# A change to a kernel

A Trainium2 kernel in raw Bass. Each change is traced through the code before it is run; then its result is given, and at the end why.

## The inputs

From the reference program:

~~~python
kernel_name = 'mk_flamingo_gated_d1_seqx_r8_191c3a'
~~~

The reference program's inputs, by name, type and shape:

~~~text
x: float32 [64, 128, 128]
ctx_1024: float32 [64, 77, 128]
g_xattn: float32 [1]
g_ffn: float32 [1]
L0_xattn_wq: float32 [128, 128]
L0_xattn_wk: float32 [128, 128]
L0_xattn_wv: float32 [128, 128]
L0_ffn_Wr: float32 [128, 8]
L0_ffn_br: float32 [8]
L0_ffn_W1: float32 [8, 128, 256]
L0_ffn_b1: float32 [8, 256]
L0_ffn_W2: float32 [8, 256, 128]
L0_ffn_b2: float32 [8, 128]
~~~

## The kernel

This version passes the check below. Parts that the changes do not touch are left out, as marked.

~~~python
from contextlib import ExitStack
import concourse.bass as bass
from concourse import mybir
ALU = mybir.AluOpType
ACT = mybir.ActivationFunctionType
AXIS_X = mybir.AxisListType.X
F32 = mybir.dt.float32
BF16 = mybir.dt.bfloat16
U32 = mybir.dt.uint32
I32 = mybir.dt.int32
EPS = 1e-5
CHUNKS = (12, 12, 12, 12, 8)
DENSE = 8
MAX_LAG = 8
SCORE_LAG = 13
OUT_LAG = 14
ROUTER_LAG = 20
def upper(ap):
    return ap.bitcast(BF16).rearrange("p (n t) -> p n t", t=2)[:, :, 1]
def clip(n, top):
    return max(0, min(n, top))
def flamingo_kernel(nc, x, ctx_t, g_xattn, g_ffn, w_att_t, w_router, b_router, w1, b1, w2, b2, out):
    B, S, D = x.shape
    NG, _, KEYS4 = ctx_t.shape
    NB = B // NG
    KEYS = KEYS4 // NB
    HEADS, DEPTH = 16, D // 16
    PER = 4
    HG = HEADS // PER
    ROWS = 128 // PER
    E = w_router.shape[1]
    HID = w1.shape[1] // E
    HC = HID // 128
    VW = DEPTH + 1
    WIDE = NB * S
    SCALE = 1.0 / float(DEPTH) ** 0.5
    assert S == 128 and D == 128 and NB == 4 and E == 8
    NC = len(CHUNKS)
    SEQ0 = [sum(CHUNKS[:c]) for c in range(NC)]
    QUADS = [(2 * n + 8) // 4 for n in CHUNKS]
    TILES = [4 * q for q in QUADS]
    QUAD0 = [sum(QUADS[:c]) for c in range(NC)]
    NQ = sum(QUADS)
    NMAX, TMAX = max(CHUNKS), max(TILES)
    SB, G0 = sum(CHUNKS), sum(CHUNKS) // NB
    assert SB + DENSE == B and all(n % NB == 0 for n in CHUNKS) and DENSE == 2 * NB
    CHUNK_OF = [c for c, n in enumerate(CHUNKS + (DENSE,)) for _ in range(n)]
    SEQ0.append(SB)
    CHUNK_OF_QUAD = [c for c in range(NC) for _ in range(QUADS[c])]
    LAST_ATT = B + OUT_LAG
    ROUTED = [SEQ0[c] + CHUNKS[c] - NB + ROUTER_LAG for c in range(NC)]
    RANKED = [t + 2 for t in ROUTED]
    PLACED = [t + 5 for t in ROUTED]
    SCATTER_AT, QUAD_AT, ADD_AT = [], [], []
    t = 0
    while len(ADD_AT) < SB:
        late = t >= LAST_ATT
        for _ in range(2):
            last = QUAD0[CHUNK_OF[len(ADD_AT)]] + QUADS[CHUNK_OF[len(ADD_AT)]] - 1 if len(ADD_AT) < SB else NQ
            if len(SCATTER_AT) < SB and PLACED[CHUNK_OF[len(SCATTER_AT)]] < t:
                SCATTER_AT.append(t)
            elif len(QUAD_AT) > last and QUAD_AT[last] + 3 <= t:
                ADD_AT.append(t)
        if len(QUAD_AT) < NQ and t not in RANKED:
            c = CHUNK_OF_QUAD[len(QUAD_AT)]
            whole = SEQ0[c] + CHUNKS[c]
            if len(SCATTER_AT) >= whole and SCATTER_AT[whole - 1] + (2 if late else 4) <= t:
                QUAD_AT.append(t)
        t += 1
    GATHERED = [ADD_AT[b // NB * NB + NB - 1] for b in range(SB)]
    SUM_AT = [GATHERED[b] + (2 if GATHERED[b] >= LAST_ATT else 4 + b % NB // 2) for b in range(SB)]
    assert SUM_AT == sorted(SUM_AT)
    GATED_ALL = B - NB + ROUTER_LAG
    DENSE_AT = []
    t = GATED_ALL + 1
    while len(DENSE_AT) < DENSE // NB * E:
        DENSE_AT.append(t)
        t += 2 if t < QUAD_AT[-1] else 1
    STORE_AT = [SUM_AT[NB * g + NB - 1] + 2 for g in range(G0)] + [DENSE_AT[E - 1] + 2, DENSE_AT[2 * E - 1] + 2]
    SLOTS = max(STORE_AT) + 1
    with ExitStack() as stack:
        def sb(name, shape, dt=F32):
            return stack.enter_context(nc.sbuf_tensor(name, shape, dt))
        def sem(name):
            return stack.enter_context(nc.semaphore(name))
        ident = sb("ident", [128, 128])
        ident_b = sb("ident_b", [128, 128], BF16)
        w_att = sb("w_att", [128, 3 * D])
        wq_sb, wk_sb, wv_sb = w_att[:, 0:D], w_att[:, D:2 * D], w_att[:, 2 * D:3 * D]
        w1_sb = sb("w1_sb", [128, E * HID])
        w1_lo = sb("w1_lo", [128, E * HID], BF16)
        w2_sb = sb("w2_sb", [128, E * HC * D])
        wr_sb = sb("wr_sb", [128, E])
        br_sb = sb("br_sb", [128, E])
        b1_cols = sb("b1_cols", [128, E * HC])
        b2_split = sb("b2_split", [96, E * HID], BF16)
        ones_b = sb("ones_b", [96, 128], BF16)
        gates_in = sb("gates_in", [128, 2])
        tanh_g = sb("tanh_g", [128, 2])
        power = sb("power", [128, NB])
        zeros_b = sb("zeros_b", [128, WIDE], BF16)
        ones_k = sb("ones_k", [2 * PER, HG * KEYS4], BF16)
        ones_sq = sb("ones_sq", [128, 128], BF16)
        before_b = sb("before_b", [128, 128], BF16)
        countdown = sb("countdown", [128, E])
        upto = sb("upto", [128, E, E])
        upto_one = sb("upto_one", [128, E, E])
        tile_rows = sb("tile_rows", [128, NMAX])
        tile_no = sb("tile_no", [128, TMAX])
        xs_all = sb("xs_all", [128, B, D])
        ctx_in = [sb(f"ctx_in{i}", [128, KEYS4]) for i in range(2)]
        stats1 = sb("stats1", [128, 6])
        mv1 = [sb(f"mv1_{i}", [128, NB, 2]) for i in range(2)]
        ve1 = [sb(f"ve1_{i}", [128, NB]) for i in range(2)]
        rstd1 = [sb(f"rstd1_{i}", [128, NB]) for i in range(2)]
        xn1 = sb("xn1", [128, NB, D])
        xT1 = sb("xT1", [128, WIDE])
        q_hl = [sb(f"q_hl{i}", [128, 2, WIDE], BF16) for i in range(2)]
        k_hl = [sb(f"k_hl{i}", [128, 2, KEYS4], BF16) for i in range(2)]
        v_cols = [sb(f"v_cols{i}", [KEYS, NB, HEADS, VW]) for i in range(3)]
        q_st = [sb(f"q_st{i}", [128, HG, WIDE], BF16) for i in range(3)]
        k_st = [sb(f"k_st{i}", [128, HG, NB, PER, KEYS], BF16) for i in range(3)]
        neg_max = sb("neg_max", [128, 2, PER, HG, NB // 2])
        nm_hl = sb("nm_hl", [128, PER, 2, HG * NB // 2], BF16)
        nmT = sb("nmT", [128 // 2, S], BF16)
        probs = [sb(f"probs{h}", [KEYS, PER * S]) for h in range(HG)]
        oT = sb("oT", [128, HG * S])
        o_rden = sb("o_rden", [128, HEADS])
        o_norm = sb("o_norm", [128, HEADS, DEPTH])
        stats2 = sb("stats2", [128, 6])
        mv2 = [sb(f"mv2_{i}", [128, NB, 2]) for i in range(2)]
        ve2 = [sb(f"ve2_{i}", [128, NB]) for i in range(2)]
        rstd2 = [sb(f"rstd2_{i}", [128, NB]) for i in range(2)]
        xn2 = sb("xn2", [128, NB, D])
        xT2 = sb("xT2", [128, WIDE])
        rows = [sb(f"rows{i}", [128, NMAX, 2 * D], BF16) for i in range(2)]
        logits = sb("logits", [128, NMAX, E])
        best = [sb(f"best{k}", [128, NMAX]) for k in range(2)]
        is_best = [sb(f"is_best{k}", [128, NMAX, E]) for k in range(2)]
        ranked = [sb(f"ranked{k}", [128, NMAX, E]) for k in range(2)]
        rank_no = [sb(f"rank_no{k}", [128, NMAX]) for k in range(2)]
        chosen = [sb(f"chosen{k}", [128, NMAX, E]) for k in range(2)]
        masked = sb("masked", [128, NMAX, E])
        both = sb("both", [128, NMAX + 1, E], BF16)
        gap = sb("gap", [128, NMAX])
        gap_exp = sb("gap_exp", [128, NMAX])
        gap_one = sb("gap_one", [128, NMAX])
        gap_inv = sb("gap_inv", [128, NMAX])
        gate = [[sb(f"gate{k}_{i}", [128, NMAX]) for i in range(5)] for k in range(2)]
        gate_all = sb("gate_all", [128, DENSE, E])
        more_rows = sb("more_rows", [128, E, NMAX])
        n_tiles = sb("n_tiles", [128, E])
        tile_end_parts = sb("tile_end_parts", [128, E, E])
        tile_end = sb("tile_end", [128, E])
        row0 = sb("row0", [128, E])
        place = sb("place", [128, NMAX, E])
        placed = [sb(f"placed{k}", [128, NMAX, E]) for k in range(2)]
        at_f = [sb(f"at_f{k}", [128, NMAX]) for k in range(2)]
        at = [[sb(f"at{k}_{i}", [128, NMAX], U32) for i in range(4)] for k in range(2)]
        past = sb("past", [128, TMAX, E])
        past_sum = sb("past_sum", [128, TMAX])
        tile_w = [sb(f"tile_w{i}", [128, TMAX], I32) for i in range(2)]
        tile_b = [sb(f"tile_b{i}", [128, TMAX], I32) for i in range(2)]
        xsT = [sb(f"xsT{i}", [128, 2, 512], BF16) for i in range(3)]
        hidden = sb("hidden", [128, 4, 2, HC, 128])
        ys = [sb(f"ys{i}", [128, 4, D]) for i in range(2)]
        back = [sb(f"back{k}", [128, 16, D]) for k in range(2)]
        dense_rows = q_hl
        dense_hidden = [q_st[i][:].rearrange("p h n -> p (h n)").bitcast(F32).rearrange("p (m n) -> p m n", m=HC)
                        for i in range(2)]
        q_dram = [nc.dram_tensor(f"q_dram{i}", [128, 4, WIDE], BF16).ap() for i in range(2)]
        k_dram = [nc.dram_tensor(f"k_dram{i}", [ROWS, 4, HG, KEYS4], BF16).ap() for i in range(2)]
        nm_dram = [nc.dram_tensor(f"nm_dram{i}", [128 // 2, S], BF16).ap() for i in range(2)]
        xs_dram = [nc.dram_tensor(f"xs_dram{i}", [TMAX * 128, 2 * D], BF16).ap() for i in range(2)]
        ys_dram = [nc.dram_tensor(f"ys_dram{i}", [TMAX * 128, D], F32).ap() for i in range(2)]
        flat = "p a b -> p (a b)"
        b2_rows, b2_rest = (back[k][:].rearrange(flat)[0:96, 0:E * D] for k in range(2))
        def bank(name):
            return stack.enter_context(nc.psum_tensor(name, [128, 512], F32))
        max_bank = bank("max_scores")
        score_bank = [bank("scores0"), bank("scores1")]
        oT_bank = bank("bank_oT")
        o_bank = bank("o")
        group_bank = bank("group")
        hidden_bank = bank("hidden_p")
        y_bank = bank("y")
        router_out = slice(PER * KEYS, PER * KEYS + NB * E)
        def per(name, n):
            return [sem(f"{name}{i}") for i in range(n)]
        s_wa, s_gin, s_w = sem("attention_weights_loaded"), sem("gates_loaded"), sem("expert_weights_loaded")
        s_bias = sem("biases_loaded")
        s_b1c = sem("b1_columns_loaded")
        s_const = sem("constant_planes_stored")
        s_zeros, s_ones = sem("zeros_made"), sem("ones_of_k_made")
        s_dhi, s_dlo, s_drelu, s_dsum = (sem("dense_" + n) for n in ("rows_hi", "rows_lo", "hidden_made", "output_added"))
        s_gall = sem("gates_of_all_experts_step")
        p_dhid, p_dy = sem("pe_dense_hidden"), sem("pe_dense_y")
        s_x = per("x_loaded", NG)
        s_ctx = per("ctx_loaded", 2)
        s_qw, s_kw, s_nw = per("q_stored", 2), per("k_stored", 2), per("max_stored", 2)
        s_qst, s_kst = per("q_stacked", 3), per("k_stacked", 3)
        s_nst = [per("first_max_stacked", 3), per("second_max_stacked", 3)]
        s_clear = per("rows_of_tiles_cleared", 2)
        s_scat = per("rows_scattered", NC)
        s_xs = per("tiles_loaded", 3)
        s_yst = per("outputs_stored", 2)
        s_back = per("outputs_gathered", NG)
        s_out = sem("result_stored")
        s_power, s_ident0, s_ident, s_fill = sem("power_filled"), sem("ident_cleared"), sem("ident_made"), sem("constants_made")
        s_ozero, s_kzero0, s_kzero = sem("bank_oT_cleared"), sem("first_k_stack_cleared"), sem("k_stacks_cleared")
        s_wlo, s_b2s = sem("w1_lo_made"), sem("b2_split_step")
        s_tanh = sem("tanh_made")
        s_bn1, s_mv1, s_ve1, s_rstd1, s_xn1 = (sem(n + "1_made") for n in ("stats", "mean_var", "var_eps", "rstd", "xn"))
        s_bn2, s_mv2, s_ve2, s_rstd2, s_xn2 = (sem(n + "2_made") for n in ("stats", "mean_var", "var_eps", "rstd", "xn"))
        s_xT1, s_qhi, s_qlo, s_khi, s_klo, s_v = (sem(n + "_made") for n in ("xT1", "q_hi", "q_lo", "k_hi", "k_lo", "v"))
        s_max, s_nm, s_nmT = sem("max_made"), sem("max_halves_made"), sem("max_turned")
        s_exp, s_oT, s_rden, s_onorm, s_x1 = (sem(n + "_made") for n in ("exp", "oT", "o_rden", "o_norm", "x1"))
        s_xT2, s_rhi, s_rlo, s_logit = (sem(n + "_made") for n in ("xT2", "rows_hi", "rows_lo", "logits"))
        s_rt, s_gexp, s_place = sem("routing_step"), sem("gap_exp_made"), sem("places_of_experts_made")
        s_relu, s_ys, s_half, s_sum = sem("hidden_made"), sem("ys_made"), sem("first_output_added"), sem("second_output_added")
        p_k, p_xT1, p_q, p_v, p_nm = (sem("pe_" + n) for n in ("k", "xT1", "q", "v", "max_turned"))
        p_max, p_st, p_pv, p_oT = (sem("pe_" + n) for n in ("max_scores", "scores", "values", "o_turned"))
        p_xT2, p_rt, p_rank, p_hid, p_y = (sem("pe_" + n) for n in ("xT2", "router", "ranks", "hidden", "y"))
        CHOSEN, BOTH, GATED, ROUTE = 12, 14, 18, 33
        FILLS = 12
        SIZES = CHUNKS + (DENSE,)
        def active(s):
            return 0 <= s < B
        def group_on(g):
            return 0 <= g < NG
        def place_of(b):
            c = CHUNK_OF[b]
            return c, b - SEQ0[c]
        def quads_at(s):
            return [q for q in range(NQ) if QUAD_AT[q] == s]
        def quads_before(s):
            return len([q for q in range(NQ) if QUAD_AT[q] < s])
        def ranks_before(s):
            return len([c for c in range(NC) if RANKED[c] < s])
        def max_to(b, h):
            return (max_bank, score_bank[0], score_bank[1], y_bank)[h] if b < NB else max_bank
        def dense_before(s):
            return len([n for n in range(len(DENSE_AT)) if DENSE_AT[n] < s])
        def two_banks(q):
            return QUAD_AT[q] >= GATED_ALL
        def dense_at(s):
            return [n for n in range(len(DENSE_AT)) if DENSE_AT[n] == s]
        def slots(slot):
            for t in range(SLOTS):
                slot(t)
        block = stack.enter_context(nc.Block())
        @block.sync
        def _(sp):
            x_g = x.rearrange("(g i) s d -> g s i d", i=NB)
            out_g = out.rearrange("(g i) s d -> g s i d", i=NB)
            def load_x(g):
                sp.dma_start(xs_all[:, NB * g:NB * (g + 1), :], x_g[g]).then_inc(s_x[g], 16)
            def load_ctx(g):
                if g >= 2:
                    sp.wait_ge(p_v, g - 1)
                sp.dma_start(ctx_in[g % 2][:], ctx_t[g]).then_inc(s_ctx[g % 2], 16)
            def store_k(g):
                sp.wait_ge(s_klo, g + 1)
                if g >= 2:
                    sp.wait_ge(s_kst[(g - 2) % 3], 16 * PER * ((g - 2) // 3 + 1))
                for t, half in ((0, 0), (2, 0), (1, 1)):
                    sp.dma_start(k_dram[g % 2][:, t, :, :].rearrange("p h n -> h p n"), k_hl[g % 2][:, half, :]
                                 ).then_inc(s_kw[g % 2], 16)
            def stack_k(g):
                sp.wait_ge(s_kw[g % 2], 48 * (g // 2 + 1))
                if g >= 3:
                    sp.wait_ge(p_st, HG * NB * (g - 2))
                if g < 3:
                    if g == 0:
                        sp.wait_ge(s_kzero0, 1)
                    else:
                        sp.wait_ge(s_kzero, g)
                    sp.wait_ge(s_const, 96)
                planes = k_dram[g % 2].rearrange("p t h (i k) -> (p t) (h i) k", i=NB)
# ... lines 280 to 282 left out
            def store_q(g):
                sp.wait_ge(s_qlo, g + 1)
                if g >= 2:
                    sp.wait_ge(s_qst[(g - 2) % 3], 16 * ((g - 2) // 3 + 1))
                sp.dma_start(q_dram[g % 2][:, 0:2, :], q_hl[g % 2][:, 0:1, :].to_broadcast(
                    [128, 2, WIDE])).then_inc(s_qw[g % 2], 16)
                sp.dma_start(q_dram[g % 2][:, 2, :], q_hl[g % 2][:, 1, :]).then_inc(s_qw[g % 2], 16)
            def stack_q(g):
                sp.wait_ge(s_qw[g % 2], 32 * (g // 2 + 1))
                if g >= 3:
                    sp.wait_ge(p_st, HG * NB * (g - 2))
                sp.dma_start(q_st[g % 3][:], q_dram[g % 2].rearrange("(h p) t n -> (p t) h n", h=HG)
                             ).then_inc(s_qst[g % 3], 16)
            def store_max(g, half):
                sp.wait_ge(s_nmT, 2 * g + half + 1)
                sp.dma_start(nm_dram[half], nmT[:]).then_inc(s_nw[half], 16)
            def stack_max(g, half):
                sp.wait_ge(s_nw[half], 16 * (g + 1))
                sp.dma_start(q_st[g % 3][3::16, :, half * 2 * S:(half + 1) * 2 * S],
                             nm_dram[half].rearrange("(a h i) q -> a h (i q)", a=2 * PER, h=HG)).then_inc(s_nst[half][g % 3], 16)
            def load_tiles(q):
                c = CHUNK_OF_QUAD[q]
                sp.wait_ge(s_scat[c], 32 * CHUNKS[c])
                if q >= 3:
                    sp.wait_ge(p_hid, 2 * (q - 2))
                first = 512 * (q - QUAD0[c])
                for h in range(2):
                    sp.dma_start(xsT[q % 3][:, h, :], xs_dram[c % 2][first:first + 512, h * D:(h + 1) * D],
                                 transpose=True).then_inc(s_xs[q % 3], 16)
            def store_out(g):
                if g < G0:
                    sp.wait_ge(s_sum, NB * (g + 1))
                else:
                    sp.wait_ge(s_dsum, NB * E * (g - G0 + 1))
                sp.dma_start(out_g[g], xs_all[:, NB * g:NB * (g + 1), :]).then_inc(s_out, 16)
            def slot(t):
# ... lines 319 to 339 left out
                for g in range(NG):
                    if t == STORE_AT[g]:
                        store_out(g)
                for q in quads_at(t + 1):
# ... lines 344 to 352 left out
        def _(pe):
            mm = nc.tensor.matmul
            def seq_cut(b, width):
                return slice((b % NB) * width, (b % NB + 1) * width)
            def project_k(g):
                pe.wait_ge(s_ctx[g % 2], 16 * (g // 2 + 1))
                if g >= 4:
                    pe.wait_ge(s_xT2, clip(g - 3, NG))
                elif g >= 1:
                    pe.wait_ge(s_v, g)
                mm(group_bank[:, 0:KEYS4], wk_sb, ctx_in[g % 2][:], start=True, stop=True).then_inc(p_k, 1)
            def turn_x1(g):
                pe.wait_ge(s_klo, g + 1)
                pe.wait_ge(s_xn1, NB * (g + 1))
                for i in range(NB):
                    last = nc.tensor.transpose(group_bank[:, i * S:(i + 1) * S], xn1[:, i, :], ident[:])
                last.then_inc(p_xT1, 1)
            def project_q(g):
                pe.wait_ge(s_xT1, g + 1)
                mm(group_bank[:], wq_sb, xT1[:], start=True, stop=True).then_inc(p_q, 1)
            def project_v(g):
                pe.wait_ge(s_qlo, g + 1)
                for i in range(NB):
                    last = mm(group_bank[0:KEYS, i * D:(i + 1) * D], ctx_in[g % 2][:, i * KEYS:(i + 1) * KEYS], wv_sb,
                              start=True, stop=True, skip_group_check=True)
                last.then_inc(p_v, 1)
            def turn_x2(g):
                pe.wait_ge(s_v, clip(g + 4, NG))
                if g + 4 > NG:
                    pe.wait_ge(s_xT2, g)
                pe.wait_ge(s_xn2, NB * (g + 1))
                for i in range(NB):
                    last = nc.tensor.transpose(group_bank[:, i * S:(i + 1) * S], xn2[:, i, :], ident[:])
                last.then_inc(p_xT2, 1)
# ... lines 387 to 399 left out
            def turn_max(g, half):
                pe.wait_ge(s_nm, 2 * (2 * g + half + 1))
                b = NB * (g + 2) + 2 * half + 1 - OUT_LAG
                if active(b):
                    pe.wait_ge(s_onorm, b + 1)
                nc.tensor.transpose(o_bank[:].bitcast(BF16)[0:64, 0:S], nm_hl[:].rearrange("p j t c -> p (j t c)"),
                                    ident_b[:]).then_inc(p_nm, 1)
            def scores(b, h):
                g = b // NB
                if b % NB == 0 and h == 0:
                    pe.wait_ge(s_nst[0][g % 3], 16 * (g // 3 + 1))
                if b % NB == 2 and h == 0:
                    pe.wait_ge(s_nst[1][g % 3], 16 * (g // 3 + 1))
                if HG * b + h >= 2:
                    pe.wait_ge(s_exp, HG * b + h - 1)
                for j in range(PER):
                    last = mm(score_bank[h % 2][0:KEYS, j * S:(j + 1) * S], k_st[g % 3][:, h, b % NB, j, :],
                              q_st[g % 3][:, h, seq_cut(b, S)], start=True, stop=True, skip_group_check=True)
                last.then_inc(p_st, 1)
# ... lines 419 to 431 left out
            def turn_o(b, t):
                pe.wait_ge(s_oT, b + 1)
                if t % NB == 0 and group_on(t // NB - 3):
                    pe.wait_ge(s_nmT, 2 * (t // NB - 2))
                if t % NB == 2 and group_on(t // NB - 2):
                    pe.wait_ge(s_nmT, 2 * (t // NB - 2) + 1)
                if b:
                    pe.wait_ge(s_onorm, b)
                for h in range(HG):
                    last = nc.tensor.transpose(o_bank[:, h * S:(h + 1) * S], oT[:, h * S:(h + 1) * S], ident[:])
                last.then_inc(p_oT, 1)
            def route(g, t):
                if g == 0:
                    pe.wait_ge(s_bias, 16 * 3)
                pe.wait_ge(s_max, clip(HG * (t - MAX_LAG) + 2, HG * B))
                if g:
                    pe.wait_ge(s_logit, g)
                pe.wait_ge(s_xT2, g + 1)
                for i in range(NB):
                    last = mm(max_bank[:, router_out][:, i * E:(i + 1) * E], xT2[:, i * S:(i + 1) * S], wr_sb[:],
                              start=True, stop=True, skip_group_check=True)
                last.then_inc(p_rt, 1)
            def ranks(c):
                n = CHUNKS[c]
                pe.wait_ge(s_rt, ROUTE * c + BOTH)
                if quads_before(RANKED[c]):
                    pe.wait_ge(s_ys, quads_before(RANKED[c]))
                o = y_bank[:, 0:(n + 1) * E]
                mm(o, before_b[:], both[:, 0:n + 1, :].rearrange("p n e -> p (n e)"), start=True, stop=False,
                   skip_group_check=True)
                for k in range(n):
                    last = mm(o[:, (k + 1) * E:], ones_sq[:], both[:, k:k + 1, :].to_broadcast([128, n - k, E]),
                              start=False, stop=(k == n - 1), skip_group_check=True)
                last.then_inc(p_rank, 1)
            held = {}
            def name_weights(q):
                c = CHUNK_OF_QUAD[q]
                at_tile = 4 * (q - QUAD0[c])
                if at_tile == 0:
                    pe.wait_ge(s_rt, ROUTE * (c + 1))
                _, held[q] = nc.values_load_multi_w_load_instructions(
                    tile_w[c % 2][0:1, at_tile:at_tile + 4], engines=[mybir.EngineType.PE], min_val=0,
                    max_val=(E - 1) * HID, skip_runtime_bounds_check_because="DVE clamps the expert's number to 0..7")
# ... lines 475 to 515 left out
            def dense_units(n):
                g, e = G0 + n // E, n % E
                if n == 0:
                    pe.wait_ge(s_exp, HG * B)
# ... lines 520 to 613 left out
        def _(act):
            copy = nc.scalar.copy
            def clear_k(i):
                copy(k_st[i][:].rearrange("p h i j k -> p (h i) (j k)"), zeros_b[:, None, 0:KEYS4].to_broadcast(
                    [128, HG * NB, KEYS4])).then_inc(s_kzero, 1)
            def turned_max(g, half):
                k = 2 * g + half
                act.wait_ge(p_nm, k + 1)
                if k:
                    act.wait_ge(s_nw[(k - 1) % 2], 16 * ((k - 1) // 2 + 1))
                copy(nmT[:], o_bank[:].bitcast(BF16)[0:64, 0:S]).then_inc(s_nmT, 1)
            def output_rows(b):
                act.wait_ge(p_pv, HG * (b + 1))
                if b:
                    act.wait_ge(p_oT, b)
                copy(oT[:], oT_bank[:]).then_inc(s_oT, 1)
            def exp_scores(b, h):
                act.wait_ge(p_st, HG * b + h + 1)
                if b:
                    act.wait_ge(p_pv, HG * (b - 1) + h + 1)
                nc.scalar.activation(probs[h][:], score_bank[h % 2][0:KEYS, :], ACT.Exp, scale=SCALE).then_inc(s_exp, 1)
            def k_high(g):
                act.wait_ge(p_k, g + 1)
                if g >= 2:
                    act.wait_ge(s_kw[g % 2], 48 * (g // 2))
                copy(k_hl[g % 2][:, 0, :], group_bank[:, 0:KEYS4]).then_inc(s_khi, 1)
            def q_high(g):
                act.wait_ge(p_q, g + 1)
                if g >= 2:
                    act.wait_ge(s_qw[g % 2], 32 * (g // 2))
                copy(q_hl[g % 2][:, 0, :], group_bank[:]).then_inc(s_qhi, 1)
            def turned_x1(g):
                act.wait_ge(p_xT1, g + 1)
                if g:
                    act.wait_ge(p_q, g)
                copy(xT1[:], group_bank[:]).then_inc(s_xT1, 1)
            def v_columns(g):
                act.wait_ge(p_v, g + 1)
                if g == 0:
                    act.wait_ge(s_fill, FILLS)
                if g >= 3:
                    act.wait_ge(p_pv, HG * NB * (g - 2))
                copy(v_cols[g % 3][:, :, :, 0:DEPTH], group_bank[0:KEYS, :].rearrange(
                    "p (i h d) -> p i h d", i=NB, h=HEADS)).then_inc(s_v, 1)
            def turned_x2(g):
                act.wait_ge(p_xT2, g + 1)
                if g:
                    act.wait_ge(p_rt, g)
                copy(xT2[:], group_bank[:]).then_inc(s_xT2, 1)
            def rows_high(g):
                c, i = place_of(NB * g)
                act.wait_ge(s_xn2, NB * (g + 1))
                if i == 0 and c < 2:
                    act.wait_ge(s_b2s, 5)
                if i == 0 and c >= 2:
                    act.wait_ge(s_scat[c - 2], 32 * CHUNKS[c - 2])
                copy(rows[c % 2][:, i:i + NB, 0:D], xn2[:]).then_inc(s_rhi, 1)
            held = {}
            def name_biases(q):
                c = CHUNK_OF_QUAD[q]
                at_tile = 4 * (q - QUAD0[c])
                if at_tile == 0:
                    act.wait_ge(s_rt, ROUTE * (c + 1))
                if q == 0:
                    act.wait_ge(s_b1c, 16)
                _, held[q] = nc.values_load_multi_w_load_instructions(
                    tile_b[c % 2][0:1, at_tile:at_tile + 4], engines=[mybir.EngineType.Activation], min_val=0,
                    max_val=(E - 1) * HC, skip_runtime_bounds_check_because="DVE clamps the expert's number to 0..7")
# ... lines 682 to 694 left out
            def outputs(q):
                act.wait_ge(p_y, q + 1)
                if q >= 2:
                    act.wait_ge(s_yst[q % 2], 16 * (q // 2))
                copy(ys[q % 2][:].rearrange("p t d -> p (t d)"), y_bank[:]).then_inc(s_ys, 1)
            def store_y(q):
                c = CHUNK_OF_QUAD[q]
                act.wait_ge(s_ys, q + 1)
                if q == QUAD0[c] and c >= 2:
                    for g in range(SEQ0[c - 2] // NB, SEQ0[c - 1] // NB):
                        act.wait_ge(s_back[g], 16 * 2 * NB)
                first = 512 * (q - QUAD0[c])
                act.dma_start(ys_dram[c % 2][first:first + 512, :].rearrange(
                    "(t p) w -> p t w", p=128), ys[q % 2][:]).then_inc(s_yst[q % 2], 16)
            def gap_exponent(c):
                n = SIZES[c]
                act.wait_ge(s_rt, ROUTE * c + CHOSEN)
                nc.scalar.activation(gap_exp[:, 0:n], gap[:, 0:n], ACT.Exp).then_inc(s_gexp, 1)
            def b2_part(k):
                halves = b2_split[:].rearrange("p (e t d) -> p e t d", e=E, t=2)[:, :, 0, :]
                r = slice(32 * k, 32 * k + 1)
                part = (upper(b2_rows[r, :]), upper(b2_rest[r, :]), b2_rows[r, :])[k]
                act.wait_ge(s_fill, FILLS)
                act.wait_ge(s_b2s, 2)
                copy(halves[r], part.rearrange("p (e d) -> p e d", e=E)).then_inc(s_b2s, 1)
            def dense_rows_high(g):
                act.wait_ge(s_xT2, g + 1)
                act.wait_ge(s_qw[g % 2], 32 * (NG // 2))
                copy(dense_rows[g % 2][:, 0, :], xT2[:]).then_inc(s_dhi, 1)
            def dense_relu(n):
                for m in range(HC):
                    j = (n % E) * HC + m
                    act.wait_ge(p_dhid, HC * n + m + 1)
                    if n >= 2:
                        act.wait_ge(p_dy, n - 1)
                    if n == 0 and m == 0:
                        act.wait_ge(s_b1c, 16)
                    nc.scalar.activation(dense_hidden[n % 2][:, m, :], score_bank[m][:], ACT.Relu,
                                         bias=b1_cols[:, j:j + 1]).then_inc(s_drelu, 1)
            def slot(t):
# ... lines 735 to 789 left out
                if r == 3 and group_on(u - 4):
                    if u - 4 < G0:
                        rows_high(u - 4)
                    turned_x2(u - 4)
                    if u - 4 >= G0:
                        dense_rows_high(u - 4)
                for c in range(NC):
                    if t == ROUTED[c] + 1:
                        gap_exponent(c)
                if t == GATED_ALL:
                    gap_exponent(NC)
            act.wait_ge(s_zeros, 1)
# ... lines 802 to 819 left out
        def _(dve):
            V = nc.vector
            def stats1_of(b):
                dve.wait_ge(s_x[b // NB], 16)
                if b:
                    dve.wait_ge(s_mv1, b)
                V.bn_stats(stats1[:], xs_all[:, b, :]).then_inc(s_bn1, 1)
            def mean_var1(b):
                g, i = b // NB, b % NB
                dve.wait_ge(s_bn1, b + 1)
                if i == 0 and g >= 2:
                    dve.wait_ge(s_xn1, NB * (g - 1))
                V.bn_aggr(mv1[g % 2][:, i, :], stats1[:]).then_inc(s_mv1, 1)
            def var_eps1(g):
                dve.wait_ge(s_mv1, NB * (g + 1))
                if g >= 2:
                    dve.wait_ge(s_rstd1, g - 1)
                V.tensor_scalar_add(ve1[g % 2][:], mv1[g % 2][:, :, 1], EPS).then_inc(s_ve1, 1)
            def normed1(g):
                dve.wait_ge(s_rstd1, g + 1)
                if g:
                    dve.wait_ge(p_xT1, g)
                for i in range(NB):
                    V.tensor_scalar(xn1[:, i, :], xs_all[:, NB * g + i, :], mv1[g % 2][:, i, 0:1],
                                    rstd1[g % 2][:, i:i + 1], ALU.subtract, ALU.mult).then_inc(s_xn1, 1)
            def stats2_of(b):
                dve.wait_ge(s_x1, b + 1)
                if b:
                    dve.wait_ge(s_mv2, b)
                V.bn_stats(stats2[:], xs_all[:, b, :]).then_inc(s_bn2, 1)
            def mean_var2(b):
                g, i = b // NB, b % NB
                dve.wait_ge(s_bn2, b + 1)
                if i == 0 and g >= 2:
                    dve.wait_ge(s_xn2, NB * (g - 1))
                V.bn_aggr(mv2[g % 2][:, i, :], stats2[:]).then_inc(s_mv2, 1)
            def var_eps2(g):
                dve.wait_ge(s_mv2, NB * (g + 1))
                if g >= 2:
                    dve.wait_ge(s_rstd2, g - 1)
                V.tensor_scalar_add(ve2[g % 2][:], mv2[g % 2][:, :, 1], EPS).then_inc(s_ve2, 1)
            def normed2(g):
                dve.wait_ge(s_rstd2, g + 1)
                if g:
                    dve.wait_ge(p_xT2, g)
                    dve.wait_ge(s_rlo, clip(g, G0))
                for i in range(NB):
                    V.tensor_scalar(xn2[:, i, :], xs_all[:, NB * g + i, :], mv2[g % 2][:, i, 0:1],
                                    rstd2[g % 2][:, i:i + 1], ALU.subtract, ALU.mult).then_inc(s_xn2, 1)
            def rows_low(g):
                c, i = place_of(NB * g)
                dve.wait_ge(s_rhi, g + 1)
                V.tensor_tensor(rows[c % 2][:, i:i + NB, D:2 * D], xn2[:], rows[c % 2][:, i:i + NB, 0:D],
                                ALU.subtract).then_inc(s_rlo, 1)
            def k_low(g):
                dve.wait_ge(s_khi, g + 1)
                V.tensor_tensor(k_hl[g % 2][:, 1, :], group_bank[:, 0:KEYS4], k_hl[g % 2][:, 0, :],
                                ALU.subtract).then_inc(s_klo, 1)
            def q_low(g):
                dve.wait_ge(s_qhi, g + 1)
                V.tensor_tensor(q_hl[g % 2][:, 1, :], group_bank[:], q_hl[g % 2][:, 0, :],
                                ALU.subtract).then_inc(s_qlo, 1)
            def head_max(b, h):
                g, i = b // NB, b % NB
                dve.wait_ge(p_max, HG * b + h + 1)
                if i % 2 == 0 and h == 0 and g:
                    dve.wait_ge(s_nm, 2 * (2 * g - 1 + i // 2))
                V.tensor_reduce(neg_max[:, i // 2, :, h, i % 2], max_to(b, h)[:, 0:PER * KEYS].rearrange(
                    "p (j k) -> p j k", j=PER), AXIS_X, ALU.max, negate=True).then_inc(s_max, 1)
            def max_halves(g, half):
                maxes = neg_max[:, half].rearrange("p j h i -> p (j h i)")
                hi = upper(maxes).rearrange("p (j c) -> p j c", j=PER)
                dve.wait_ge(s_max, HG * (NB * g + 2 * half + 2))
                if 2 * g + half:
                    dve.wait_ge(p_nm, 2 * g + half)
                V.tensor_copy(nm_hl[:, :, 0, :], hi).then_inc(s_nm, 1)
                V.tensor_tensor(nm_hl[:, :, 1, :], maxes.rearrange("p (j c) -> p j c", j=PER), hi,
                                ALU.subtract).then_inc(s_nm, 1)
            def heads_normed(b):
                heads = o_bank[:].rearrange("p (h v) -> p h v", h=HEADS)
                dve.wait_ge(p_oT, b + 1)
                if b:
                    dve.wait_ge(s_onorm, b)
                V.reciprocal(o_rden[:], heads[:, :, DEPTH]).then_inc(s_rden, 1)
                dve.wait_ge(s_rden, b + 1)
                if b:
                    dve.wait_ge(s_x1, b)
                V.tensor_tensor(o_norm[:], heads[:, :, 0:DEPTH], o_rden[:].unsqueeze(2).to_broadcast(
                    [128, HEADS, DEPTH]), ALU.mult).then_inc(s_onorm, 1)
            def add_attention(b):
                if b == 0:
                    dve.wait_ge(s_tanh, 1)
                dve.wait_ge(s_xn1, NB * (b // NB + 1))
                dve.wait_ge(s_onorm, b + 1)
                V.scalar_tensor_tensor(out=xs_all[:, b, :], in0=o_norm[:].rearrange("p h d -> p (h d)"),
                                       scalar=tanh_g[:, 0:1], in1=xs_all[:, b, :], op0=ALU.mult,
                                       op1=ALU.add).then_inc(s_x1, 1)
            def make_logits(g):
                c, i = place_of(NB * g)
                dve.wait_ge(p_rt, g + 1)
                if i == 0 and c:
                    dve.wait_ge(s_rt, ROUTE * (c - 1) + 6)
                V.tensor_tensor(logits[:, i:i + NB, :], max_bank[:, router_out].rearrange("p (i e) -> p i e", i=NB),
                                br_sb[:, None, :].to_broadcast([128, NB, E]), ALU.add).then_inc(s_logit, 1)
            def choose(c, k):
# ... lines 925 to 930 left out
                if r:
                    dve.wait_ge(s_rt, r)
                V.tensor_reduce(best[k][:, 0:n], values, AXIS_X, ALU.max).then_inc(s_rt, 1)
                dve.wait_ge(s_rt, r + 1)
                V.tensor_tensor(is_best[k][:, 0:n, :], values, best[k][:, 0:n].unsqueeze(2).to_broadcast(cube),
# ... lines 936 to 939 left out
                dve.wait_ge(s_rt, r + 3)
                V.tensor_reduce(rank_no[k][:, 0:n], ranked[k][:, 0:n, :], AXIS_X, ALU.max).then_inc(s_rt, 1)
                dve.wait_ge(s_rt, r + 4)
                V.tensor_tensor(chosen[k][:, 0:n, :], ranked[k][:, 0:n, :],
# ... lines 944 to 950 left out
            def choose_both(c):
                n, r = CHUNKS[c], ROUTE * c + CHOSEN
                if c:
                    dve.wait_ge(p_rank, c)
                V.memset(both[:, n, :], 0.0).then_inc(s_rt, 1)
                dve.wait_ge(s_rt, r + 1)
                V.tensor_tensor(both[:, 0:n, :], chosen[0][:, 0:n, :], chosen[1][:, 0:n, :], ALU.add).then_inc(s_rt, 1)
# ... lines 958 to 970 left out
            def gates_of_all():
                first, second = (gate[k][NC % 5][:, 0:DENSE].unsqueeze(2).to_broadcast([128, DENSE, E]) for k in range(2))
                dve.wait_ge(s_rt, ROUTE * NC + CHOSEN + 4)
                V.tensor_tensor(placed[0][:, 0:DENSE, :], chosen[0][:, 0:DENSE, :], first, ALU.mult).then_inc(s_gall, 1)
                V.tensor_tensor(placed[1][:, 0:DENSE, :], chosen[1][:, 0:DENSE, :], second, ALU.mult).then_inc(s_gall, 1)
                dve.wait_ge(s_gall, 2)
                V.tensor_tensor(gate_all[:], placed[0][:, 0:DENSE, :], placed[1][:, 0:DENSE, :], ALU.add).then_inc(s_gall, 1)
            def dense_rows_low(g):
                dve.wait_ge(s_dhi, g - G0 + 1)
                V.tensor_tensor(dense_rows[g % 2][:, 1, :], xT2[:], dense_rows[g % 2][:, 0, :],
                                ALU.subtract).then_inc(s_dlo, 1)
            def dense_add(n):
                g, e = G0 + n // E, n % E
                y = (oT_bank, o_bank)[n % 2]
                dve.wait_ge(p_dy, n + 1)
# ... lines 986 to 991 left out
                for i in range(NB):
                    to = xs_all[:, NB * g + i, :]
                    V.scalar_tensor_tensor(out=to, in0=y[:, i * D:(i + 1) * D],
                                           scalar=gate_all[:, NB * g + i - SB, e:e + 1], in1=to, op0=ALU.mult,
                                           op1=ALU.add).then_inc(s_dsum, 1)
            def count_tiles(c):
                n, r = CHUNKS[c], ROUTE * c + GATED
                ranks = y_bank[:, 0:(n + 1) * E].rearrange("p (n e) -> p n e", e=E)
                dve.wait_ge(p_rank, c + 1)
# ... lines 1001 to 1016 left out
            def find_places(c, k):
                n, r = CHUNKS[c], ROUTE * c + GATED + 5 + 3 * k
                if k == 0:
                    dve.wait_ge(s_place, c + 1)
                V.tensor_tensor(placed[k][:, 0:n, :], chosen[k][:, 0:n, :], place[:, 0:n, :], ALU.mult).then_inc(s_rt, 1)
                dve.wait_ge(s_rt, r + 1)
                V.tensor_reduce(at_f[k][:, 0:n], placed[k][:, 0:n, :], AXIS_X, ALU.add).then_inc(s_rt, 1)
                dve.wait_ge(s_rt, r + 2)
                if c >= 4:
                    for g in range(SEQ0[c - 4] // NB, SEQ0[c - 3] // NB):
                        dve.wait_ge(s_back[g], 16 * 2 * NB)
                V.tensor_copy(at[k][c % 4][:, 0:n], at_f[k][:, 0:n]).then_inc(s_rt, 1)
# ... lines 1029 to 1043 left out
            def add_experts(b):
                g = b // NB
                c, i = place_of(b)
                to = xs_all[:, b, :]
                dve.wait_ge(s_back[g], 16 * 2 * NB)
                dve.wait_ge(s_rt, ROUTE * c + GATED)
                V.scalar_tensor_tensor(out=to, in0=back[0][:, b % 16, :], scalar=gate[0][c % 5][:, i:i + 1], in1=to,
                                       op0=ALU.mult, op1=ALU.add).then_inc(s_half, 1)
                dve.wait_ge(s_half, b + 1)
                V.scalar_tensor_tensor(out=to, in0=back[1][:, b % 16, :], scalar=gate[1][c % 5][:, i:i + 1], in1=to,
                                       op0=ALU.mult, op1=ALU.add).then_inc(s_sum, 1)
            def split_experts(part):
                half = slice(part * (E * HID // 2), (part + 1) * (E * HID // 2))
                dve.wait_ge(s_w, 16 * 8)
                V.tensor_tensor(w1_lo[:, half], w1_sb[:, half], upper(w1_sb[:])[:, half],
                                ALU.subtract).then_inc(s_wlo, 1)
# ... lines 1060 to 1074 left out
            def slot(t):
# ... lines 1076 to 1081 left out
                if active(mx):
                    head_max(mx, 0)
                if r == 0 and 0 <= u - 5 < G0:
                    rows_low(u - 5)
                if r == 0 and G0 <= u - 5 < NG:
                    dense_rows_low(u - 5)
                if active(t):
# ... lines 1089 to 1103 left out
                if active(ob):
                    add_attention(ob)
                    stats2_of(ob)
                for b in range(SB):
                    if SUM_AT[b] == t:
                        add_experts(b)
                for n in dense_at(t - 1):
# ... lines 1111 to 1123 left out
                for c in range(NC):
                    if ROUTED[c] <= t <= PLACED[c]:
                        routing_step(c, t - ROUTED[c])
                if t == GATED_ALL:
                    choose(NC, 0)
                    choose(NC, 1)
# ... lines 1130 to 1135 left out
        def _(pool):
            G = nc.gpsimd
            def rstd1_of(g):
                pool.wait_ge(s_ve1, g + 1)
                if g >= 2:
                    pool.wait_ge(s_xn1, NB * (g - 1))
                G.tensor_tensor(rstd1[g % 2][:], ve1[g % 2][:], power[:], ALU.pow).then_inc(s_rstd1, 1)
            def rstd2_of(g):
                pool.wait_ge(s_ve2, g + 1)
                if g >= 2:
                    pool.wait_ge(s_xn2, NB * (g - 1))
                G.tensor_tensor(rstd2[g % 2][:], ve2[g % 2][:], power[:], ALU.pow).then_inc(s_rstd2, 1)
# ... lines 1148 to 1165 left out
            def scatter(b, n):
                c, i = place_of(b)
                if i == 0:
                    if c < 2:
                        pool.wait_ge(s_clear[c], 16 * 8)
                    pool.wait_ge(s_rt, ROUTE * (c + 1))
                    pool.wait_ge(s_rlo, (SEQ0[c] + CHUNKS[c]) // NB)
                    if c >= 2:
                        for q in range(QUAD0[c - 1] - 3, QUAD0[c - 1]):
# ... lines 1175 to 1195 left out
            def split_bias(of, rest, done):
                pool.wait_ge(s_bias, 16 * 3)
                G.tensor_tensor(rest, of, upper(of), ALU.subtract).then_inc(done, 1)
                pool.wait_ge(done, 1)
                G.tensor_tensor(of[64:96], rest[64:96], upper(rest[64:96]), ALU.subtract).then_inc(done, 1)
                pool.wait_ge(done, 2)
            def slot(t):
# ... lines 1203 to 1209 left out
                n = 0
                for b in range(SB):
                    if SCATTER_AT[b] == t:
                        scatter(b, n)
                        n += 1
                for b in range(SB):
                    if ADD_AT[b] == t:
                        gather(b, n)
# ... lines 1218 to 1246 left out
def kernel(x, ctx_1024, g_xattn, g_ffn, L0_xattn_wq, L0_xattn_wk, L0_xattn_wv, L0_ffn_Wr, L0_ffn_br,
# ... lines 1248 to 1253 left out
    B, K, D = ctx.shape
    E, _, H = np.asarray(L0_ffn_W1).shape
# ... lines 1256 to 1269 left out
    aps = [nc.dram_tensor(k, v.shape, mybir.dt.from_np(v.dtype), kind="ExternalInput").ap()
           for k, v in arrays.items()]
    out = nc.dram_tensor("out", x.shape, F32, kind="ExternalOutput").ap()
# ... lines 1273 to 1276 left out
~~~

## The check

Each version is built for the chip and then run in the instruction-level simulator with its race detector on. The run must end, and the outputs must be finite and agree with the reference within bounds. A version can fail by a data race, a semaphore race, a deadlock, NaN or inf, wrong values, a read of memory that it has not written, or a refusal by the build. The simulator fills memory that was never written with NaN and refuses most reads of bytes that still belong to an earlier tile.

## Change 1, to the kernel above

~~~diff
--- before.py
+++ after.py
@@ -9,8 +9,8 @@
 U32 = mybir.dt.uint32
 I32 = mybir.dt.int32
 EPS = 1e-5
-CHUNKS = (12, 12, 12, 12, 8)
-DENSE = 8
+CHUNKS = (12, 12, 12, 12, 12)
+DENSE = 4
 MAX_LAG = 8
 SCORE_LAG = 13
 OUT_LAG = 14
@@ -43,7 +43,7 @@
     NQ = sum(QUADS)
     NMAX, TMAX = max(CHUNKS), max(TILES)
     SB, G0 = sum(CHUNKS), sum(CHUNKS) // NB
-    assert SB + DENSE == B and all(n % NB == 0 for n in CHUNKS) and DENSE == 2 * NB
+    assert SB + DENSE == B and all(n % NB == 0 for n in CHUNKS) and DENSE % NB == 0
     CHUNK_OF = [c for c, n in enumerate(CHUNKS + (DENSE,)) for _ in range(n)]
     SEQ0.append(SB)
     CHUNK_OF_QUAD = [c for c in range(NC) for _ in range(QUADS[c])]
@@ -69,14 +69,14 @@
         t += 1
     GATHERED = [ADD_AT[b // NB * NB + NB - 1] for b in range(SB)]
     SUM_AT = [GATHERED[b] + (2 if GATHERED[b] >= LAST_ATT else 4 + b % NB // 2) for b in range(SB)]
-    assert SUM_AT == sorted(SUM_AT)
-    GATED_ALL = B - NB + ROUTER_LAG
+    SUM_AT = [max(SUM_AT[:b + 1]) for b in range(SB)]
+    GATED_ALL = max(B - NB + ROUTER_LAG, PLACED[-1] + 1)
     DENSE_AT = []
     t = GATED_ALL + 1
     while len(DENSE_AT) < DENSE // NB * E:
         DENSE_AT.append(t)
         t += 2 if t < QUAD_AT[-1] else 1
-    STORE_AT = [SUM_AT[NB * g + NB - 1] + 2 for g in range(G0)] + [DENSE_AT[E - 1] + 2, DENSE_AT[2 * E - 1] + 2]
+    STORE_AT = [SUM_AT[NB * g + NB - 1] + 2 for g in range(G0)] + [DENSE_AT[E * i - 1] + 2 for i in range(1, DENSE // NB + 1)]
     SLOTS = max(STORE_AT) + 1
     with ExitStack() as stack:
         def sb(name, shape, dt=F32):
~~~

### Trace

1. Hunks in order.
   - `CHUNKS` becomes five twelves and `DENSE` 4. This touches `SEQ0`, `QUADS`, `rows`, `gate_all`, `G0` and every schedule list.
   - The assert becomes `DENSE % NB == 0`.
   - `SUM_AT` is made monotone by a running maximum in place of an assert. `GATED_ALL` becomes `max(B - NB + ROUTER_LAG, PLACED[-1] + 1)`.
   - `STORE_AT` builds one entry per dense group.

2. Shapes. The old sum 56 + 8 gives B = 64, so NG = 16, SB = 60, G0 = 15. `QUADS` is 8 per chunk, NQ = 40, and NMAX = 12 and TMAX = 32 are unchanged. Only `gate_all` changes size, and it shrinks. `STORE_AT` has 15 + 1 = 16 entries, matching `for g in range(NG)`.

3. Routing times. `ROUTED` = 28, 40, 52, 64, 76; `RANKED` = 30, 42, 54, 66, 78; `PLACED` = 33, 45, 57, 69, 81. `GATED_ALL` = max(80, 82) = 82. Could the dense choice run in the middle of chunk 4's routing? `s_rt` is counted in program order, 33 per chunk. At 80 the dense choice would have come before routing steps 4 and 5; at 82 it follows them. `choose` for NC opens with `dve.wait_ge(s_rt, r)`, so chunk 4's reads of `chosen` finish before they are overwritten.

4. Logits. Group 15 maps to c = 5, i = 0 and overwrites rows 0 to 3 of `logits` near slot 80. Are chunk 4's values still needed? `dve.wait_ge(s_rt, ROUTE * (c - 1) + 6)` waits for 138, the end of chunk 4's first choice at 76. The body of `values` is left out.

5. Schedule by hand.
   - Scatters: 34–39, 46–51, 58–63, 70–75, 82–87.
   - Quads: 43–50, 55–62, 67–74, 79–86 (78 is in `RANKED`), 89–96.
   - Last gather of each group 0..14: 54, 56, 64, 66, 68, 76, 78, 80, 88, 90, 92, 94, 100, 102, 104.

6. Sums. Group 5 gives 80, 80, 81, 81; group 6 gives 78 + 2 = 80, out of order. The maximum lifts group 6 to 81. The comprehension reads the old list until it is rebound, so every entry is right. `s_half` at `b + 1` stays in order, and each sum still waits for `s_back[g]`.

7. Reuse of `back`, 16 slots. Gather 36 at 89 follows sum 20 at 80; gather 40 at 91 follows sum 24 at 81; gather 56 at 103 follows sum 40 at 94. Every sum is scheduled before its slot returns, so a wait for it in `gather` (partly left out) makes no cycle.

8. Group 14 is now sparse. `rows_high(14)` fills `rows[0]` indices 8..11, after `s_scat[2]` was awaited at i = 0. `normed2(15)` waits `s_rlo` ≥ clip(15, 15) = 15, and `rows_low(14)` makes the fifteenth increment. The scatter waits for (48 + 12) / 4 = 15: equal.

9. Other chunk 4 buffers. `at[k][0]` waits for `s_back` of groups 0 to 2, gathered by 64. `ys_dram[0]` waits for groups 6 to 8, gathered by 88, before the stores from quad 32 at 89. `xs_dram[0]` is guarded by the loop over quads 21–23, whose body is left out. `gate[k][0]` for the dense group replaces chunk 0's gates, last summed at 69.

10. Dense group 15 alone. It uses `q_hl[1]`; `s_qw[1]` ≥ 256 covers its last store. `dense_rows_low` waits `s_dhi` ≥ 1. Units run at 83, 85, …, 97, with `PE` waiting for all of `s_exp` first. `dense_add` indexes `gate_all` with 60 + i - 60 = 0..3, within DENSE = 4. `s_dsum` reaches 8 × 4 = 32, exactly what `store_out(15)` awaits at 99.

11. Does store 15 at 99 before store 12 at 104 block SP? The last `load_tiles` is in slot 95, and the dense adds end at 98, so nothing the dense adds need lies behind that wait.

12. PSUM. `ranks(4)` at 78 waits for 24 `s_ys`, all earlier quads; the next quad is at 79, the same distance as 54/55 and 66/67. `two_banks` now starts at quad 27 (slot 82), an odd number; `hidden_part` and `relu` are left out, so parity there cannot be checked. Group 15's router output is read near 80, before that slot.

13. Weighing. No printed line yields a fault. The riskiest change is the dense choice after chunk 4, closed by `GATED_ALL` = 82 and the `s_rt` wait. The remaining doubt is the parity in left-out code. The forecast is a pass.

Verdict before the run: it passes the check (chance of passing: 80 in 100).

### Result

The version passed the check. It also gave the right result on a Trainium2 chip.

## Why change 1 passed

A near version deadlocked:

~~~text
DeadlockException: Deadlock detected!
simulate(): machine quiescent with 18 timeline(s) still parked — deadlock:
  core 0 I-15467: parked on SemWait { wait: SyncWait { sync_type: semaphore, id: 218, ant_name: Some("routing_step"), wait_mode: sem_ge_imm, wait_value: Some(177), wait_reg: None }, receive_overhead_ns: 8 }
  core 0 I-19254: parked on SemWait { wait: SyncWait { sync_type: semaphore, id: 218, ant_name: Some("routing_step"), wait_mode: sem_ge_imm, wait_value: Some(165), wait_reg: None }, receive_overhead_ns: 7 }
[cut]
~~~

From that version to this one:

~~~diff
--- before.py
+++ after.py
@@ -71,5 +71,5 @@
     SUM_AT = [GATHERED[b] + (2 if GATHERED[b] >= LAST_ATT else 4 + b % NB // 2) for b in range(SB)]
     SUM_AT = [max(SUM_AT[:b + 1]) for b in range(SB)]
-    GATED_ALL = B - NB + ROUTER_LAG
+    GATED_ALL = max(B - NB + ROUTER_LAG, PLACED[-1] + 1)
     DENSE_AT = []
     t = GATED_ALL + 1
~~~

The pass turns on where the dense choice sits in the vector queue. With five twelves, `ROUTED[4]` is 76 and `PLACED[4]` is 81, so `if ROUTED[c] <= t <= PLACED[c]` calls chunk 4's routing at slots 76 to 81. `GATED_ALL = max(B - NB + ROUTER_LAG, PLACED[-1] + 1)` gives max(80, 82) = 82, so `choose(NC, 0)` is issued after the last of those calls.

The near version kept 80. There `routing_step` with offset 4 still precedes the choice, but offset 5 at slot 81 comes after it. `choose` runs `dve.wait_ge(s_rt, r)`, where the line that sets `r` is left out; for the dense choice the other offsets make it ROUTE * NC = 33 * 5 = 165, which counts all of chunk 4's steps. The engine then waits for increments queued behind that wait.

The message shows "routing_step" waits for 165 and 177. The wait for 165 is likely this one, though other printed waits for chunk 4 also ask for 165. The wait for 177 fits `gap_exponent(NC)`, which waits for 165 + 12.

The kernel before the change was protected by its last chunk of 8: `PLACED[4]` was 77, below 80. The rule comes from the code: a queue cannot wait for its own later increments. The version passed in the simulator and gave the right result on the chip.

The trace in hindsight. The forecast was right. Step 3 decided it: 82 places the dense choice after chunk 4's routing, with `s_rt` counted in program order. It left unsaid that the alternative is a deadlock.

Step 3 is false where it says that at 80 the choice "would have come before routing steps 4 and 5". In slot 80 the `routing_step` call stands before `choose`, so offset 4 (80 - 76) precedes it and only offset 5 follows.

The recounted schedule, slot reuse, `s_rlo` count of 15 and `s_dsum` count of 32 hold. Steps 4, 7, 9 and 12 leaned partly on left-out lines. The run settles step 12's doubt about `two_banks` starting at the odd quad 27: that schedule passes.

To carry over. When a change resizes the chunks of a fixed slot schedule, recompute the slot of each stage that waits on a shared step counter, and check that every increment it counts on its own engine is issued before that wait.
